# A change to a kernel

A Trainium2 kernel in raw Bass. Each change is traced through the code before it is run; then its result is given, and at the end why.

## The inputs

From the reference program:

~~~python
kernel_name = 'mk_prb_d1_jaxref_r4_1b7da6'
~~~

The reference program's inputs, by name, type and shape:

~~~text
L0_attn_hidden_states: float32 [1, 2048, 1024]
L0_attn_in_proj_w: float32 [10304, 1024]
L0_attn_conv_weight: float32 [6144, 4]
L0_attn_conv_bias: float32 [6144]
L0_attn_dt_bias: float32 [64]
L0_attn_A_log: float32 [64]
L0_attn_D: float32 [64]
L0_attn_norm_weight: float32 [4096]
L0_attn_out_proj_w: float32 [1024, 4096]
L0_ffn_W_base: float32 [1024, 1024]
L0_ffn_b_base: float32 [1024]
L0_ffn_W_router: float32 [8, 1024]
L0_ffn_A: float32 [8, 16, 1024]
L0_ffn_B: float32 [8, 1024, 16]
~~~

## The kernel

This version passes the check below. Parts that the changes do not touch are left out, as marked.

~~~python
import concourse.bass as bass
from concourse import mybir
from contextlib import ExitStack
F32 = mybir.dt.float32
F32R = mybir.dt.float32r
U32 = mybir.dt.uint32
ALU = mybir.AluOpType
ACT = mybir.ActivationFunctionType
L, DM, H, P, N, G = 2048, 1024, 64, 64, 128, 8
I = H * P
HPG = H // G
GC = I // G
TB = 512
NQ = L // TB
Q = 128
NC = TB // Q
KD = DM // 128
XT = GC // 128
NSET = XT + 2
KZ = GC // 128
OT = DM // 128
NE, RANK = 8, 16
# ... lines 23 to 26 left out
PER_G = 14
SLOTS = 1 + NSET + 10 + 6 * PER_G + 17 + 4
K_DT, K_FIRST = 0, 1
K_X = 11
K_OUT = 7
K_TAIL = 20
# ... lines 33 to 38 stand in the diff
S_STEPS = NC + 2
LN_STEPS = 4
CR_DENSE, CR_EVAC, CR_2, CR_Y = 4, 2, 2, 4
def layer_kernel(nc, x_tok, x_tr, w_slots, group_const, dt_bias, a_log, d_skip, b_base, lora_b, out_tr):
    ctx = ExitStack()
    with ctx:
        def sb(name, shape, dt=F32):
            return ctx.enter_context(nc.sbuf_tensor(name, shape, dt))
        def pb(name):
            return ctx.enter_context(nc.psum_tensor(name, [128, 512], F32))
        def sem(name):
            return ctx.enter_context(nc.semaphore(name))
        xn_hi = sb("xn_hi", [128, KD, TB], F32R)
        xn_lo = sb("xn_lo", [128, KD, TB], F32R)
        w_raw = [sb(f"w_raw{i}", [128, 1024]) for i in range(2)]
        w_hl = [sb(f"w_hl{i}", [128, 2, 2, 512], F32R) for i in range(2)]
        xT = [sb(f"xT{i}", [128, XT, TB]) for i in range(2)]
        BC = [sb(f"BC{i}", [128, 2, TB]) for i in range(2)]
        BT, CT = ([bc[:, i, :] for bc in BC] for i in range(2))
# ... lines 58 to 61 left out
        S_all = sb("S_all", [128, G, GC])
        S_cur = sb("S_cur", [128, GC])
        S_dec = sb("S_dec", [128, GC])
        acc = sb("acc", [128, OT, TB])
        z_hi = sb("z_hi", [128, XT, TB], F32R)
        z_lo = sb("z_lo", [128, XT, TB], F32R)
        z_t = sb("z_t", [128, XT, Q])
        x_ck = sb("x_ck", [128, GC])
        B_hi, B_lo = sb("B_hi", [128, N], F32R), sb("B_lo", [128, N], F32R)
# ... lines 71 to 77 stand in the diff
        xD = sb("xD", [128, GC])
        y = sb("y", [128, GC])
        yn = [sb(f"yn{i}", [128, GC]) for i in range(2)]
        ssq = sb("ssq", [128, 1])
        rstd = sb("rstd", [128, 2])
        cum_b = [sb(f"cum_b{i}", [128, HPG, Q]) for i in range(2)]
# ... lines 84 to 86 left out
        tok_g = sb("tok_g", [128, 5 * NC, HPG])
        D_all = sb("D_all", [128, H])
        D_g = sb("D_g", [128, HPG])
        consts = sb("consts", [128, G + 1, NCONST])
        const_g = sb("const_g", [128, NCONST])
        halo = sb("halo", [128, G + 1, NSET, 3])
        halo_in = sb("halo_in", [128, NSET, 3])
        halo_out = sb("halo_out", [128, NSET, 3])
        x_next = [t[:].rearrange("p a b -> p (a b)") for t in (BC[0], conv_us)] * 2
        ident = sb("ident", [128, 128])
# ... lines 97 to 103 stand in the diff
        stats = sb("stats", [128, NC, 2, 6])
        ln_sync = sb("ln_sync", [128, NC])
        mv = sb("mv", [128, NC, 2])
        ln_r = sb("ln_r", [128, NC, 2])
# ... lines 108 to 111 left out
        rw = sb("rw", [128, 3, NC, NE])
        t_v, t_e, t_p, t_r, t_z, t_z2, t_a = (t[:, 0:NC * H] for t in (dtx, wx, xD, y, yn[0], yn[1], x_ck))
        t_diff = x_ck[:, NC * H:2 * NC * H]
        tk_dt, tk_w, tk_ecum, tk_elast, tk_cum = (tok[:, NC * i:NC * (i + 1), :].rearrange("p c h -> p (c h)")
# ... lines 116 to 122 stand in the diff
        x_first, xn_first = token_tiles(acc), token_tiles(xT[0]) + token_tiles(gate)
        cum_dram = nc.dram_tensor("cum_scratch", [NC, H, Q], F32).ap()
# ... lines 125 to 130 stand in the diff
        const_made = sem("const_made")
        zeroed = sem("zeroed")
        const_vec = sem("const_vec")
        const_act = sem("const_act")
        raw_loaded = [sem("raw_loaded0"), sem("raw_loaded1")]
        w_stored = [[sem(f"w_stored{s}{h}") for h in range(2)] for s in range(2)]
        w_loaded = [[sem(f"w_loaded{s}{h}") for h in range(2)] for s in range(2)]
        hi_done = sem("hi_done")
        lo0_done = sem("lo0_done")
        lo1_done = sem("lo1_done")
        dense_done = sem("dense_done")
        evac_act = sem("evac_act")
        evac_dve = sem("evac_dve")
# ... lines 144 to 149 stand in the diff
        xn_lo_done = sem("xn_lo_done")
        dt_act = sem("dt_act")
# ... lines 152 to 168 left out
        s1 = sem("s1")
        ck_evac = sem("ck_evac")
        relu_done = sem("relu_done")
        exp_done = sem("exp_done")
        cbm_done = sem("cbm_done")
        bl_done = sem("bl_done")
        m_done = sem("m_done")
        xw_done = sem("xw_done")
        cs_hi = sem("cs_hi")
        cs_lo = sem("cs_lo")
        wx_hi_done = sem("wx_hi_done")
        wx_lo_done = sem("wx_lo_done")
        xd_done = sem("xd_done")
        sdec_done = sem("sdec_done")
        s_upd = sem("s_upd")
        s2 = sem("s2")
        st_done = sem("st_done")
        y_step = sem("y_step")
# ... lines 187 to 200 left out
        def ffn_n(q, j):
            return q * DVE_EV + ((G - 1) * OT + j + 1 + CR_EVAC)
        def tail_n(q, i):
            return q * DVE_EV + (G * OT + 1 + i + 1 + CR_EVAC)
        def grp(q, g):
# ... lines 206 to 211 stand in the diff
        block = ctx.enter_context(nc.Block())
        @block.sync
        def _(sp):
            def load_x(b, i, dst):
# ... lines 216 to 227 stand in the diff
            def block_body(q, first_block, last_block):
                def split_pairs(first, end, load=True):
                    with sp.Fori(first, end) as pair:
                        for s in range(2):
                            sp.wait_ge(lo0_done, pair * 2 + (s - 1))
                            sp.dma_start(w_split[bass.ds(pair * 4 + (2 * s - 4), 1)].rearrange("o p f -> (o p) f"),
                                         half(s, 0)).then_inc(w_stored[s][0], 16)
                            sp.wait_ge(lo1_done, pair * 2 + (s - 1))
                            sp.dma_start(w_split[bass.ds(pair * 4 + (2 * s - 3), 1)].rearrange("o p f -> (o p) f"),
                                         half(s, 1)).then_inc(w_stored[s][1], 16)
                            if load:
                                sp.dma_start(w_raw[s][:],
                                             w_slots[bass.ds(pair * 2 + s, 1)].rearrange("o p f -> (o p) f"))\
                                  .then_inc(raw_loaded[s], 16)
# ... lines 242 to 278 left out
            sp.wait_ge(out_stored, 16 + NQ * 64)
        @block.gpsimd
        def _(pool):
            pool.sem_inc(xd_done, 1)
            n_made = 0
            def made(ins):
                nonlocal n_made
                n_made += 1
                ins.then_inc(const_made, 1)
            made(nc.gpsimd.memset(ident[:], 0.0))
            made(nc.gpsimd.memset(causal[:], 1.0))
# ... lines 290 to 295 stand in the diff
            made(nc.gpsimd.affine_select(out=ident[:], in_=ident[:], compare_op=ALU.not_equal, fill=1.0, base=0,
# ... lines 297 to 303 stand in the diff
                                        ALU.subtract).then_inc(lo0_done, 1)
            def ln_inv(b, i):
                n = b * NC + i
                pool.wait_ge(ln_stat, n * LN_STEPS + LN_STEPS)
# ... lines 308 to 330 stand in the diff
                        pool.wait_ge(prep_done, q * PREPS + g + 2)
                    pool.wait_ge(y_step, n * 3 + CR_Y)
                    pool.wait_ge(ck_evac, n * 2 + 1)
                    nc.gpsimd.tensor_tensor(xD[:].rearrange("t (h p) -> t h p", h=HPG),
# ... lines 335 to 351 stand in the diff
                    pool.wait_ge(sq_done, n + 1 + 1)
                    nc.gpsimd.tensor_tensor(rstd[:, 0:1], ssq[:], eps_t[:, 0:1], ALU.add).then_inc(rstd_done, 1)
# ... lines 354 to 360 stand in the diff
                def group(g, p, first=False, last=False):
                    lo(g, k_gate(first, 0))
# ... lines 363 to 419 left out
        def _(act):
            act.sem_inc(evac_act, CR_EVAC)
            act.sem_inc(sq_done, 1)
            act.sem_inc(out_stored, 16)
            def split_hi(s, h):
                nc.scalar.activation(w_hl[s][:, h, 0, :], w_raw[s][:, 512 * h:512 * h + 512], ACT.Copy).then_inc(hi_done, 1)
            def ln_high(b, i, banks=ln_banks):
                for h in range(2):
                    act.wait_ge(lnT_done, b * (2 * NC) + (2 * i + h + 1))
# ... lines 429 to 440 stand in the diff
                n_dt = 0
                def dt_step(ins):
# ... lines 443 to 447 left out
                def split(g, k):
                    s, n = k % 2, g * (PER_G // 2) + (k // 2 + 1)
                    if first_block:
                        act.wait_ge(raw_loaded[s], (n + 1) * 16)
# ... lines 452 to 455 left out
                def ev_conv(g, k, j, b):
# ... lines 457 to 465 left out
                    nc.scalar.activation(conv_u[r], bank[b][:], ACT.Identity, bias=const_g[:, BIAS0 + j:BIAS0 + j + 1],
                                         scale=const_g[:, 4 * j + 3:4 * j + 4]).then_inc(evac_act, 1)
# ... lines 468 to 470 left out
                def ev_gate(g, first, j):
# ... lines 472 to 476 left out
                    else:
                        act.wait_ge(gate_done, grp(q, g) * XT + (j - 2 + 1))
# ... lines 479 to 481 left out
                    nc.scalar.activation(conv_u[j % 2], bank[b][:], ACT.Copy,
                                         scale=const_g[:, NORM0 + j:NORM0 + j + 1]).then_inc(evac_act, 1)
                def load_cum(g, c):
                    act.dma_start(cum_b[c % 2][:], cum_dram[c, bass.ds(g * HPG, HPG), :].unsqueeze(0)
                                  .broadcast_to([128, HPG, Q])).then_inc(cumb_loaded[c % 2], 16)
                def chunk_1(g, p, c, last=False):
                    n = chunk(q, g, c)
                    act.wait_ge(xd_done, n + 1)
                    act.wait_ge(s1, n * 2 + 1)
# ... lines 491 to 511 stand in the diff
                        load_cum(g + 1, c - 2)
                def mean_square(g, c):
                    n = chunk(q, g, c)
                    act.wait_ge(y_step, n * 3 + (3 + CR_Y))
                    nc.scalar.activation(xD[:], y[:], ACT.Square, scale=float(GC) ** -0.5,
                                         accum_out=ssq[:]).then_inc(sq_done, 1)
                def z_high(g, c):
                    act.wait_ge(z_done, chunk(q, g, c) * 2 + (1 + 4))
# ... lines 520 to 526 stand in the diff
                        tanh_conv(-1, j - 1)
                    ev_conv(-1, K_FIRST + j, j, (1 + j) % 2)
# ... lines 529 to 532 left out
                dt_step(nc.scalar.activation(t_e, t_e, ACT.Exp, scale=-1.0))
# ... lines 534 to 560 left out
                def router_copy():
                    act.wait_ge(wT_done, q + 1)
                    nc.scalar.activation(w_tok[:], pU[:], ACT.Copy).then_inc(w_tok_ready, 1)
                def group(g, p, first=False, last=False):
# ... lines 565 to 572 stand in the diff
                            ev_conv(g, K_X + j, j, (K_X + j) % 2)
                    def out_unit(m):
# ... lines 575 to 598 left out
                    z_high(g, 0)
                    if last:
                        router_copy()
                    chunk_1(g, p, 2, last)
# ... lines 603 to 618 stand in the diff
                        z_high(7, 3)
                        x_unit(8)
# ... lines 621 to 646 left out
                block_body(q, False, False)
            block_body(NQ - 1, False, True)
# ... lines 649 to 655 stand in the diff
                    if 2 * i + h >= len(banks):
                        pe.wait_ge(xn_lo_done, b * (2 * NC) + (2 * i + h - 4 + 1))
                    for t in range(4):
                        mm = nc.tensor.transpose(banks[(2 * i + h) % len(banks)][:, t * 128:(t + 1) * 128],
                                                 src[i][:, (4 * h + t) * 128:(4 * h + t + 1) * 128], ident[:])
                    mm.then_inc(lnT_done, 1)
            for i in range(NC):
                ln_transpose(0, i, xn_first, ln_banks_first)
            def block_body(q, first_block, last_block):
                def weights(g, k, h):
                    if first_block:
# ... lines 667 to 674 stand in the diff
                    nc.tensor.matmul(out, lhs[0], rhs[1], start=False, stop=False)
                    return nc.tensor.matmul(out, lhs[1], rhs[0], start=False, stop=stop)
                def in_unit(g, k, b, more=None):
                    for h in range(2):
                        weights(g, k, h)
                        for t in range(4 * h, 4 * h + 4):
                            mm = three(bank[b][:], w(k, t), (xn_hi[:, t, :], xn_lo[:, t, :]), t == 0,
                                       t == KD - 1 and more is None)
                        if h == 1 and more is not None:
                            mm = more()
                        mm.then_inc(dense_done, 1)
                def gate_unit(g, first, j):
                    k = k_gate(first, j)
                    pe.wait_ge(evac_act, act_n(q, g - 1, 8 + j) if j < 2 else act_n(q, g, j - 2))
                    in_unit(g, k, (k if first else k - 4) % 2)
                def x_unit(g, first, j):
                    if j >= 2:
                        pe.wait_ge(evac_act, act_n(q, g, 4 + j - 2))
                    elif first:
                        pe.wait_ge(evac_act, act_n(q, g, 2 + j))
                    else:
                        pe.wait_ge(evac_dve, out_n(q, g, 6 + j))
                    in_unit(g, K_X + j, (K_X + j) % 2)
# ... lines 698 to 706 left out
                def out_units(g, m, tail=False):
                    k = (K_TAIL if tail else K_OUT) + m
                    for h in range(2):
# ... lines 710 to 714 left out
                        else:
                            pe.wait_ge(evac_act, act_n(q, g, 2 + i))
                        if i == 0:
                            pe.wait_ge(z_done, chunk(q, g if tail else g - 1, 3) * 2 + (2 + 4))
                        weights(g, k, h)
                        b = ((K_TAIL if tail else 3) + i) % 2
                        for t in range(KZ):
                            mm = three(bank[b][:], w(k, 4 * h + t), (z_hi[:, t, :], z_lo[:, t, :]), t == 0, t == KZ - 1)
                        mm.then_inc(dense_done, 1)
                def chunk_1(g, c, p):
                    n = chunk(q, g, c)
                    cs = slice(c * Q, (c + 1) * Q)
                    if c == 0:
                        pe.wait_ge(post, post_n(q, g, NSET - 1))
                    for j in range(XT):
                        mm = nc.tensor.transpose(pX[:, j * 128:(j + 1) * 128], xT[p][:, j, cs], ident[:])
                    mm.then_inc(s1, 1)
                    nc.tensor.transpose(pCB[:, 0:N], BT[p][:, cs], ident[:])
# ... lines 733 to 741 stand in the diff
                        if h % 4 == 0:
# ... lines 743 to 754 stand in the diff
                def chunk_3(g, c):
                    n = chunk(q, g, c)
                    pe.wait_ge(z_done, n * 2 + (4 - 1))
                    pe.wait_ge(yn_done, n + 1)
                    for j in range(XT):
                        mm = nc.tensor.transpose(pD0[:, j * 128:(j + 1) * 128], yn[c % 2][:, j * 128:(j + 1) * 128], ident[:])
                    mm.then_inc(s3, 1)
                pe.wait_ge(xn_lo_done, q * (2 * NC) + 2 * NC)
                pe.wait_ge(evac_dve, q * DVE_EV + (-1 + CR_EVAC))
# ... lines 764 to 770 stand in the diff
                        pe.wait_ge(evac_dve, q * DVE_EV + (0 + CR_EVAC))
                    elif j == 1:
                        pe.wait_ge(evac_act, q * ACT_EV + (1 + CR_EVAC))
                    else:
                        pe.wait_ge(evac_act, act_n(q, -1, 4 + j - 2))
                    in_unit(0, K_FIRST + j, (1 + j) % 2)
# ... lines 777 to 784 stand in the diff
                        nc.tensor.matmul(pY[:, 0:NC * H], causal[:], t_a, start=True, stop=True)
                        nc.tensor.matmul(pY[:, NC * H:2 * NC * H], ones[:], t_a, start=True, stop=True)\
                            .then_inc(cum_done, 1)
                    if j == 4:
                        pe.wait_ge(dt_act, q * DT_ACT + 3)
                        for c in range(NC):
                            mm = nc.tensor.matmul(pU[0:H, c * Q:(c + 1) * Q], tok[:, 4 * NC + c, :], ident[:],
                                                  start=True, stop=True)
                        mm.then_inc(cumT_done, 1)
                def router_transpose():
                    pe.wait_ge(rt_dve, q * RT_DVE + RT_DVE)
                    pe.wait_ge(s_upd, grp(q, G - 1) * S_STEPS + (1 + 1 + 1))
                    for i in range(NC):
                        mm = nc.tensor.transpose(pU[:, i * 128:(i + 1) * 128], w_tok[:, i * 128:(i + 1) * 128], ident[:])
                    mm.then_inc(wT_done, 1)
# ... lines 800 to 868 left out
        def _(dve):
            for s, n in ((evac_dve, CR_EVAC), (xn_done, CR_2), (y_step, CR_Y), (z_done, 4), (s_upd, 1)):
                dve.sem_inc(s, n)
            def lo_second_half(s, n):
                dve.wait_ge(hi_done, n)
                nc.vector.tensor_tensor(w_hl[s][:, 1, 1, :], w_raw[s][:, 512:1024], w_hl[s][:, 1, 0, :].bitcast(F32),
                                        ALU.subtract).then_inc(lo1_done, 1)
            def ln_stats(b, i, src=x_next):
                dve.wait_ge(x_loaded[i], (b + 1) * 16)
                for h in range(2):
                    nc.vector.bn_stats(stats[:, i, h, :], src[i][:, 512 * h:512 * h + 512]).then_inc(ln_stat, 1)
                dve.wait_ge(ln_stat, (b * NC + i) * LN_STEPS + 2)
# ... lines 881 to 891 stand in the diff
                    dve.wait_ge(xn_hi_done, b * (2 * NC) + (2 * i + h + 1))
                    cols = slice(i * 128, (i + 1) * 128)
                    nc.vector.tensor_tensor(xn_lo[:, 4 * h:4 * h + 4, cols],
# ... lines 895 to 921 stand in the diff
                return tok_g[:, kind * NC + c, :].unsqueeze(2).broadcast_to([128, HPG, P])
            def block_body(q, first_block, last_block):
# ... lines 924 to 939 left out
                def conv_taps(g, j):
# ... lines 941 to 946 left out
                    dve.wait_ge(evac_act, act_n(q, g, 4 + j))
                    nc.vector.tensor_copy(halo_out[:, j, :], conv_in[r][:, TB:TB + 3])
                    for t in range(3):
                        dve.wait_ge(taps, n + t + 1)
                        nc.vector.scalar_tensor_tensor(out=conv_u[r], in0=conv_in[r][:, t:t + TB],
                                                       scalar=const_g[:, 4 * j + t:4 * j + t + 1], in1=conv_u[r],
                                                       op0=ALU.mult, op1=ALU.add).then_inc(taps, 1)
                def silu(g, j, p):
                    dve.wait_ge(tanh_done, post_n(q, g + 1, j))
                    dst = xT[p][:, j, :] if j < XT else (BT, CT)[j - XT][p]
                    nc.vector.scalar_tensor_tensor(out=dst, in0=conv_in[j % 2][:, 0:TB], scalar=1.0, in1=conv_u[j % 2],
                                                   op0=ALU.add, op1=ALU.mult).then_inc(post, 1)
                def gate_tile(g, j, first):
                    if j == 0 and not first:
                        dve.wait_ge(z_done, chunk(q, g - 1, 3) * 2 + (1 + 4))
                    dve.wait_ge(evac_act, act_n(q, g, j))
                    nc.vector.scalar_tensor_tensor(out=gate[:, j, :], in0=conv_in[j % 2][:, 0:TB], scalar=1.0,
# ... lines 964 to 976 stand in the diff
                    n = chunk(q, g, c)
# ... lines 978 to 986 stand in the diff
                    dve.wait_ge(y_step, n * 3 + (1 + CR_Y))
                    nc.vector.tensor_tensor(y[:], y[:], pY[:], ALU.add).then_inc(y_step, 1)
                    dve.wait_ge(xd_done, n + 1 + 1)
                    dve.wait_ge(y_step, n * 3 + (2 + CR_Y))
                    nc.vector.tensor_tensor(y[:], y[:], xD[:], ALU.add).then_inc(y_step, 1)
                def normalize(g, c):
                    n = chunk(q, g, c)
# ... lines 994 to 1003 stand in the diff
                        dve.wait_ge(gate_done, grp(q, g) * XT + XT)
                    dve.wait_ge(s3, n + 1)
                    nc.vector.tensor_tensor(z_t[:], pD0[:].rearrange("p (j t) -> p j t", j=XT),
                                            gate[:, :, c * Q:(c + 1) * Q], ALU.mult).then_inc(z_done, 1)
                def gated_lo(g, c):
                    n = chunk(q, g, c)
# ... lines 1010 to 1021 left out
                def ffn_evac(j):
# ... lines 1023 to 1025 left out
                    if j == 0:
                        dve.wait_ge(w_tok_ready, q + 1)
                        nc.vector.tensor_tensor(w_tok[:], w_tok[:], bank[b][:], ALU.mult).then_inc(evac_dve, 1)
                    else:
                        nc.vector.scalar_tensor_tensor(out=acc[:, j - 1, :], in0=bank[b][:], scalar=bb[:, j - 1:j],
                                                       in1=acc[:, j - 1, :], op0=ALU.add, op1=ALU.add).then_inc(evac_dve, 1)
                def prep(g):
                    nc.vector.tensor_scalar(tok_g[:], tok[:, :, bass.ds(g * HPG, HPG)], 1.0, None, ALU.mult)
                    nc.vector.tensor_scalar(D_g[:], D_all[:, bass.ds(g * HPG, HPG)], 1.0, None, ALU.mult)
                    nc.vector.tensor_scalar(const_g[:], consts[:, bass.ds(g + 1, 1), :].rearrange("p a c -> p (a c)"),
                                            1.0, None, ALU.mult)
                    nc.vector.tensor_scalar(halo[:, bass.ds(g, 1), :, :].rearrange("p a j t -> p (a j t)"),
                                            halo_out[:].rearrange("p j t -> p (j t)"), 1.0, None, ALU.mult)
# ... lines 1039 to 1048 stand in the diff
                nc.vector.tensor_copy(const_g[:], consts[:, 0, :])
                nc.vector.tensor_copy(halo_in[:], halo[:, 0, :, :]).then_inc(prep_done, 1)
                def by_head(t):
                    return t.rearrange("p (c h) -> p c h", c=NC)
                rows = pD0[:, 0:NC * (H + NE)].rearrange("p (i e) -> p i e", i=NC)
                dve.wait_ge(lg_done, q + 1)
                dt_step(nc.vector.tensor_tensor(by_head(t_v), rows[:, :, 0:H], dtb[:].unsqueeze(1).broadcast_to([128, NC, H]),
                                                ALU.add), wait=False)
# ... lines 1057 to 1138 left out
                    def x_unit(j):
                        x_low(j)
                        x_conv(j)
# ... lines 1142 to 1324 left out
~~~

## The check

Each version is built for the chip and then run in the instruction-level simulator with its race detector on. The run must end, and the outputs must be finite and agree with the reference within bounds. A version can fail by a data race, a semaphore race, a deadlock, NaN or inf, wrong values, a read of memory that it has not written, or a refusal by the build. The simulator fills memory that was never written with NaN and refuses most reads of bytes that still belong to an earlier tile.

## Change 1, to the kernel above

~~~diff
--- before.py
+++ after.py
@@ -33,6 +33,7 @@
 def k_gate(g_is_0, j):
     return (7 if g_is_0 else 3) + j
 NO_GROUP = -1
+N_MADE = 16
 ACT_EV = 1 + NSET + G * XT + (G - 1) * NSET
 DVE_EV = (G - 1) * OT + (1 + OT) + OT
 PREPS = G + 1
@@ -71,7 +72,6 @@
         C_hi, C_lo = sb("C_hi", [128, Q], F32R), sb("C_lo", [128, Q], F32R)
         S_hi, S_lo = sb("S_hi", [128, GC], F32R), sb("S_lo", [128, GC], F32R)
         wx_hi, wx_lo = sb("wx_hi", [128, GC], F32R), sb("wx_lo", [128, GC], F32R)
-        CBm = sb("CBm", [128, Q])
         E = sb("E", [128, HPG, Q])
         dtx = sb("dtx", [128, GC])
         wx = sb("wx", [128, GC])
@@ -97,7 +97,8 @@
         causal = sb("causal", [128, 128])
         ones = sb("ones", [128, 128])
         iota = sb("iota", [128, NE])
-        eps_t = sb("eps_t", [128, 2])
+        eps_t = sb("eps_t", [128, 3])
+        ln_b = sb("ln_b", [128, NC, 2])
         dtb = sb("dtb", [128, H])
         A_neg = sb("A_neg", [128, H])
         bb = sb("bb", [128, OT])
@@ -116,7 +117,8 @@
                                                   for i in range(5))
         t_cumT = z_t[0:H].rearrange("p j t -> p (j t)")
         E_flat = E[:].rearrange("p h t -> p (h t)")
-        dtT = xT[0][:, XT - 1, :]
+        DT = H + NE
+        dtT = xT[0][0:DT, XT - 1, :]
         def token_tiles(t):
             return [t[:, 2 * i:2 * i + 2, :].rearrange("p a b -> p (a b)") for i in range(t.shape[1] // 2)]
         xn_next = token_tiles(xT[0]) * 2
@@ -125,6 +127,7 @@
         w_split = nc.dram_tensor("w_split", [2 * SLOTS, 128, 1024], F32).ap()
         bank = [pb("dense0"), pb("dense1")]
         pX, pCB, pD0, pU, pY, pS = pb("pX"), pb("pCB"), pb("pD0"), pb("pU"), pb("pY"), pb("pS")
+        CBm = pCB[:, N + Q:N + 2 * Q]
         ln_banks = [pCB, pX, pU, pY]
         ln_banks_first = ln_banks + [pD0, pS] + bank
         const_loaded = sem("const_loaded")
@@ -144,6 +147,7 @@
         x_loaded = [sem(f"x_loaded{i}") for i in range(NC)]
         ln_stat = sem("ln_stat")
         ln_rstd = sem("ln_rstd")
+        ln_bias = sem("ln_bias")
         xn_done = sem("xn_done")
         lnT_done = sem("lnT_done")
         xn_hi_done = sem("xn_hi_done")
@@ -206,6 +210,18 @@
             return q * G + g
         def chunk(q, g, c):
             return q * (G * NC) + g * NC + c
+        def carry_n(q, g, c, first_block):
+            if first_block:
+                return g * (NC - 1) + c
+            return chunk(q, g, c) + (1 - G)
+        def dec_n(q, g, c, first_block, last_block):
+            if first_block or last_block:
+                return q * (G * NC) - (G if last_block else 0) + g * (NC - 1) + (c + (1 if last_block else 0))
+            return chunk(q, g, c) + (1 - G)
+        def upd_n(q, g, c, last_block):
+            if last_block:
+                return q * (G * NC) + g * (NC - 1) + (c + 1)
+            return chunk(q, g, c) + 1
         def post_n(q, g, j):
             return q * (G * NSET) + g * NSET + (j + 1)
         DT_ACT, DT_DVE, RT_DVE = 7, 19, 19
@@ -216,12 +232,10 @@
                 sp.dma_start(dst[i], x_tok[bass.ds(b * TB + i * 128, 128), :]).then_inc(x_loaded[i], 16)
             def half(s, h):
                 return w_hl[s][:, h, :, :].rearrange("p a b -> p (a b)").bitcast(F32)
-            load_x(0, 0, x_first)
-            load_x(0, 1, x_first)
-            sp.dma_start(w_raw[0][:], w_slots[0]).then_inc(raw_loaded[0], 16)
-            load_x(0, 2, x_first)
-            load_x(0, 3, x_first)
-            sp.dma_start(w_raw[1][:], w_slots[1]).then_inc(raw_loaded[1], 16)
+            for i in range(NC):
+                load_x(0, i, x_first)
+            for s in range(2):
+                sp.dma_start(w_raw[s][:], w_slots[s]).then_inc(raw_loaded[s], 16)
             for t, src in ((consts, group_const), (D_all, d_skip), (bb, b_base), (lora_sb, lora_b),
                            (dtb, dt_bias), (A_neg, a_log)):
                 sp.dma_start(t[:], src).then_inc(const_loaded, 16)
@@ -290,6 +304,7 @@
             made(nc.gpsimd.memset(ones[:], 1.0))
             made(nc.gpsimd.memset(eps_t[:, 0:1], EPS))
             made(nc.gpsimd.memset(eps_t[:, 1:2], -0.5))
+            made(nc.gpsimd.memset(eps_t[:, 2:3], -1.0))
             for e in range(NE):
                 made(nc.gpsimd.memset(iota[:, e:e + 1], float(e)))
             pool.wait_ge(const_made, n_made)
@@ -297,7 +312,9 @@
                                          pattern=[[-1, 128]], channel_multiplier=1))
             made(nc.gpsimd.affine_select(out=causal[:], in_=causal[:], compare_op=ALU.is_ge, fill=0.0, base=0,
                                          pattern=[[1, 128]], channel_multiplier=-1))
-            assert n_made == 15
+            assert n_made == N_MADE
+            for t in (halo, halo_out):
+                nc.gpsimd.memset(t[:], 0.0).then_inc(zeroed, 1)
             def lo_first_half(s, n):
                 pool.wait_ge(hi_done, n)
                 nc.gpsimd.tensor_tensor(w_hl[s][:, 0, 1, :], w_raw[s][:, 0:512], w_hl[s][:, 0, 0, :].bitcast(F32),
@@ -308,23 +325,31 @@
                 nc.gpsimd.tensor_tensor(ln_r[:, i, 0:1], mv[:, i, 1:2], eps_t[:, 0:1], ALU.add).then_inc(ln_rstd, 1)
                 pool.wait_ge(ln_rstd, n * 2 + 1)
                 nc.gpsimd.tensor_tensor(ln_r[:, i, 1:2], ln_r[:, i, 0:1], eps_t[:, 1:2], ALU.pow).then_inc(ln_rstd, 1)
-            ln_inv(0, 0)
-            ln_inv(0, 1)
+            def lo_second_half(s, n):
+                pool.wait_ge(hi_done, n)
+                nc.gpsimd.tensor_tensor(w_hl[s][:, 1, 1, :], w_raw[s][:, 512:1024], w_hl[s][:, 1, 0, :].bitcast(F32),
+                                        ALU.subtract).then_inc(lo1_done, 1)
+            def ln_inv_and_bias(i):
+                pool.wait_ge(ln_stat, i * LN_STEPS + LN_STEPS)
+                nc.gpsimd.tensor_tensor(ln_r[:, i, 0:1], mv[:, i, 1:2], eps_t[:, 0:1], ALU.add).then_inc(ln_rstd, 1)
+                nc.gpsimd.tensor_tensor(ln_b[:, i, 0:1], mv[:, i, 0:1], eps_t[:, 2:3], ALU.mult).then_inc(ln_bias, 1)
+                pool.wait_ge(ln_rstd, i * 2 + 1)
+                nc.gpsimd.tensor_tensor(ln_r[:, i, 1:2], ln_r[:, i, 0:1], eps_t[:, 1:2], ALU.pow).then_inc(ln_rstd, 1)
+                pool.wait_ge(ln_rstd, i * 2 + 2)
+                pool.wait_ge(ln_bias, i * 2 + 1)
+                nc.gpsimd.tensor_tensor(ln_b[:, i, 1:2], ln_b[:, i, 0:1], ln_r[:, i, 1:2], ALU.mult).then_inc(ln_bias, 1)
+            for i in range(NC):
+                ln_inv_and_bias(i)
             for s in range(2):
                 lo_first_half(s, 2 * s + 1)
-            ln_inv(0, 2)
-            ln_inv(0, 3)
-            for t in (halo, halo_out, S_all):
-                nc.gpsimd.memset(t[:], 0.0).then_inc(zeroed, 1)
+                lo_second_half(s, 2 * s + 2)
             def block_body(q, first_block, last_block):
                 def lo(g, k):
                     if first_block:
                         lo_first_half(k % 2, g * (2 * PER_G) + (2 * (k + 2) + 1))
                 def lo_both(g, k):
                     lo(g, k)
-                    pool.wait_ge(hi_done, g * (2 * PER_G) + (2 * (k + 2) + 2))
-                    nc.gpsimd.tensor_tensor(w_hl[k % 2][:, 1, 1, :], w_raw[k % 2][:, 512:1024],
-                                            w_hl[k % 2][:, 1, 0, :].bitcast(F32), ALU.subtract).then_inc(lo1_done, 1)
+                    lo_second_half(k % 2, g * (2 * PER_G) + (2 * (k + 2) + 2))
                 def chunk_pre(g, p, c):
                     n = chunk(q, g, c)
                     if c == 0:
@@ -335,17 +360,22 @@
                                             x_ck[:].rearrange("t (h p) -> t h p", h=HPG),
                                             D_g[:].unsqueeze(2).broadcast_to([128, HPG, P]), ALU.mult)\
                         .then_inc(xd_done, 1)
+                    if first_block and c == 0:
+                        return
                     pool.wait_ge(s_upd, grp(q, g) * S_STEPS + (c + 1 + 1))
-                    nc.gpsimd.tensor_tensor(S_dec[:].rearrange("n (h p) -> n h p", h=HPG),
-                                            S_cur[:].rearrange("n (h p) -> n h p", h=HPG),
-                                            tok_g[:, 3 * NC + c, :].unsqueeze(2).broadcast_to([128, HPG, P]), ALU.mult)\
-                        .then_inc(sdec_done, 1)
-                    pool.wait_ge(cs_hi, n + 1)
+                    if not (last_block and c == NC - 1):
+                        nc.gpsimd.tensor_tensor(S_dec[:].rearrange("n (h p) -> n h p", h=HPG),
+                                                S_cur[:].rearrange("n (h p) -> n h p", h=HPG),
+                                                tok_g[:, 3 * NC + c, :].unsqueeze(2).broadcast_to([128, HPG, P]), ALU.mult)\
+                            .then_inc(sdec_done, 1)
+                    pool.wait_ge(cs_hi, carry_n(q, g, c, first_block))
                     for lo_part, raw, hi_part in ((C_lo, CT[p][:, c * Q:(c + 1) * Q], C_hi), (S_lo, S_cur[:], S_hi)):
                         ins = nc.gpsimd.tensor_tensor(lo_part[:], raw, hi_part[:].bitcast(F32), ALU.subtract)
                     ins.then_inc(cs_lo, 1)
                 def wx_low(g, c):
-                    pool.wait_ge(wx_hi_done, chunk(q, g, c) + 1)
+                    if last_block and c == NC - 1:
+                        return
+                    pool.wait_ge(wx_hi_done, upd_n(q, g, c, last_block))
                     nc.gpsimd.tensor_tensor(wx_lo[:], wx[:], wx_hi[:].bitcast(F32), ALU.subtract).then_inc(wx_lo_done, 1)
                 def inv_rms(g, c):
                     n = chunk(q, g, c)
@@ -354,7 +384,6 @@
                     pool.wait_ge(rstd_done, n * 2 + 1)
                     nc.gpsimd.tensor_tensor(rstd[:, 1:2], rstd[:, 0:1], eps_t[:, 1:2], ALU.pow).then_inc(rstd_done, 1)
                 if first_block:
-                    pool.wait_ge(lo1_done, 2)
                     lo_both(0, K_DT)
                     for j in range(NSET):
                         lo_both(0, K_FIRST + j)
@@ -429,12 +458,24 @@
                     nc.scalar.activation(xn_hi[:, 4 * h:4 * h + 4, i * 128:(i + 1) * 128],
                                          banks[(2 * i + h) % len(banks)][:].rearrange("p (k t) -> p k t", k=4), ACT.Copy)\
                         .then_inc(xn_hi_done, 1)
-            for i in range(NC):
-                if i < 2:
-                    act.wait_ge(raw_loaded[i], 16)
-                    split_hi(i, 0)
-                    split_hi(i, 1)
-                ln_high(0, i, ln_banks_first)
+            def ln_apply_first(i):
+                act.wait_ge(ln_bias, i * 2 + 2)
+                nc.scalar.activation(xn_first[i], x_first[i], ACT.Identity, bias=ln_b[:, i, 1:2], scale=ln_r[:, i, 1:2])\
+                    .then_inc(xn_done, 1)
+            def split_first(s):
+                act.wait_ge(raw_loaded[s], 16)
+                split_hi(s, 0)
+                split_hi(s, 1)
+            ln_apply_first(0)
+            ln_apply_first(1)
+            ln_high(0, 0, ln_banks_first)
+            ln_apply_first(2)
+            ln_high(0, 1, ln_banks_first)
+            ln_apply_first(3)
+            ln_high(0, 2, ln_banks_first)
+            split_first(0)
+            ln_high(0, 3, ln_banks_first)
+            split_first(1)
             act.wait_ge(const_loaded, 96)
             nc.scalar.activation(A_neg[:], A_neg[:], ACT.Exp).then_inc(const_act, 1)
             def block_body(q, first_block, last_block):
@@ -491,21 +532,24 @@
                     nc.scalar.activation(x_ck[:], pX[:], ACT.Copy).then_inc(ck_evac, 1)
                     act.wait_ge(s1, n * 2 + 2)
                     nc.scalar.activation(B_hi[:], pCB[:, 0:N], ACT.Copy).then_inc(ck_evac, 1)
-                    nc.scalar.activation(C_hi[:], CT[p][:, c * Q:(c + 1) * Q], ACT.Copy)
+                    if not (first_block and c == 0):
+                        nc.scalar.activation(C_hi[:], CT[p][:, c * Q:(c + 1) * Q], ACT.Copy)
                     act.wait_ge(cumb_loaded[c % 2], (q * (2 * G) + g * 2 + (c // 2 + 1)) * 16)
                     for h in range(HPG):
                         ins = nc.scalar.activation(E[:, h, :], cum_b[c % 2][:, h, :], ACT.Relu, scale=-1.0,
                                                    bias=tok_g[:, 4 * NC + c, h:h + 1])
                         if h % 4 == 3:
                             ins.then_inc(relu_done, 1)
-                    act.wait_ge(s_upd, grp(q, g) * S_STEPS + (c + 1 + 1))
-                    nc.scalar.activation(S_hi[:], S_cur[:], ACT.Copy).then_inc(cs_hi, 1)
+                    if not (first_block and c == 0):
+                        act.wait_ge(s_upd, grp(q, g) * S_STEPS + (c + 1 + 1))
+                        nc.scalar.activation(S_hi[:], S_cur[:], ACT.Copy).then_inc(cs_hi, 1)
                     for h in range(2):
                         act.wait_ge(relu_done, n * 2 + (h + 1))
                         nc.scalar.activation(E_flat[:, 512 * h:512 * h + 512], E_flat[:, 512 * h:512 * h + 512], ACT.Exp,
                                              scale=-1.0).then_inc(exp_done, 1)
-                    act.wait_ge(xw_done, n * 2 + 2)
-                    nc.scalar.activation(wx_hi[:], wx[:], ACT.Copy).then_inc(wx_hi_done, 1)
+                    if not (last_block and c == NC - 1):
+                        act.wait_ge(xw_done, n * 2 + 2)
+                        nc.scalar.activation(wx_hi[:], wx[:], ACT.Copy).then_inc(wx_hi_done, 1)
                     if c < 2:
                         load_cum(g, c + 2)
                     elif not last:
@@ -520,7 +564,7 @@
                     nc.scalar.activation(z_hi[:, :, c * Q:(c + 1) * Q], z_t[:], ACT.Copy).then_inc(zhi_done, 1)
                 split(0, K_DT)
                 act.wait_ge(dense_done, dense_n(q, 0, K_DT, 1))
-                nc.scalar.activation(dtT, bank[0][:], ACT.Copy).then_inc(evac_act, 1)
+                nc.scalar.activation(dtT, bank[0][0:DT, :], ACT.Copy).then_inc(evac_act, 1)
                 def first_unit(j):
                     split(0, K_FIRST + j)
                     if j >= 1:
@@ -565,8 +609,10 @@
                     def gate_unit(j):
                         split(g, k_gate(first, j))
                         ev_gate(g, first, j)
-                    def x_unit(j):
+                    def x_unit(j, z=None):
                         split(g, K_X + j)
+                        if z is not None:
+                            z_high(g, z)
                         if not last:
                             if j >= 1:
                                 tanh_conv(g, j - 1)
@@ -603,16 +649,18 @@
                     x = [2, 4, 4, 6, 6] if first else [0, 3, 4, 6, 7] if last else [0, 2, 3, 5, 6]
                     for j in range(x[0], x[1]):
                         x_unit(j)
-                    z_high(g, 1)
+                    if x[1] == x[2]:
+                        z_high(g, 1)
                     for j in range(x[1], x[2]):
-                        x_unit(j)
+                        x_unit(j, 1 if j == x[1] else None)
                     mean_square(g, 2)
                     chunk_1(g, p, 3, last)
                     for j in range(x[2], x[3]):
                         x_unit(j)
-                    z_high(g, 2)
+                    if x[3] == x[4]:
+                        z_high(g, 2)
                     for j in range(x[3], x[4]):
-                        x_unit(j)
+                        x_unit(j, 2 if j == x[3] else None)
                     mean_square(g, 3)
                     if last:
                         x_unit(7)
@@ -649,7 +697,7 @@
         @block.tensor
         def _(pe):
             pe.sem_inc(dense_done, CR_DENSE)
-            pe.wait_ge(const_made, 15)
+            pe.wait_ge(const_made, N_MADE)
             def ln_transpose(b, i, src=xn_next, banks=ln_banks):
                 pe.wait_ge(xn_done, b * NC + (i + 1 + CR_2))
                 for h in range(2):
@@ -667,8 +715,8 @@
                         pe.wait_ge(lo0_done if h == 0 else lo1_done, g * PER_G + (k + 1))
                     else:
                         pe.wait_ge(w_loaded[k % 2][h], load_n(q, g, k) * 16)
-                def w(k, t):
-                    cols = slice(t % 4 * 128, t % 4 * 128 + 128)
+                def w(k, t, rows=128):
+                    cols = slice(t % 4 * 128, t % 4 * 128 + rows)
                     return (w_hl[k % 2][:, t // 4, 0, cols], w_hl[k % 2][:, t // 4, 1, cols])
                 def three(out, lhs, rhs, start, stop):
                     nc.tensor.matmul(out, lhs[0], rhs[0], start=start, stop=False)
@@ -733,9 +781,11 @@
                     nc.tensor.matmul(pCB[:, N:N + Q], BT[p][:, cs], CT[p][:, cs], start=True, stop=True).then_inc(s1, 1)
                 def chunk_2(g, c, p):
                     n = chunk(q, g, c)
-                    pe.wait_ge(cs_lo, n + 1)
-                    pe.wait_ge(y_step, n * 3 - 2 + CR_Y)
-                    three(pS[:], (C_hi[:], C_lo[:]), (S_hi[:], S_lo[:]), True, True).then_inc(s2, 1)
+                    carried = not (first_block and c == 0)
+                    if carried:
+                        pe.wait_ge(cs_lo, carry_n(q, g, c, first_block))
+                        pe.wait_ge(y_step, n * 3 - 2 + CR_Y)
+                        three(pS[:], (C_hi[:], C_lo[:]), (S_hi[:], S_lo[:]), True, True).then_inc(s2, 1)
                     pe.wait_ge(y_step, n * 3 + (0 + CR_Y))
                     pe.wait_ge(xw_done, n * 2 + 1)
                     for h in range(HPG):
@@ -743,12 +793,14 @@
                             pe.wait_ge(m_done, n * 2 + (h // 4 + 1))
                         mm = nc.tensor.matmul(pY[:, h * P:(h + 1) * P], E[:, h, :], dtx[:, h * P:(h + 1) * P],
                                               start=True, stop=True)
-                    mm.then_inc(s2, 1)
+                    mm.then_inc(s2, 1 if carried else 2)
                 def chunk_2b(g, c, after_router=False):
                     n = chunk(q, g, c)
+                    if last_block and c == NC - 1:
+                        return
                     pe.wait_ge(bl_done, n + 1)
-                    pe.wait_ge(wx_lo_done, n + 1)
-                    pe.wait_ge(s_upd, grp(q, g) * S_STEPS + (c + 1 + 1))
+                    pe.wait_ge(wx_lo_done, upd_n(q, g, c, last_block))
+                    pe.wait_ge(s_upd, grp(q, g) * S_STEPS + (c + 1 + (0 if first_block and c == 0 else 1)))
                     if after_router:
                         pe.wait_ge(w_tok_ready, q + 1)
                     three(pU[:], (B_hi[:], B_lo[:]), (wx_hi[:], wx_lo[:]), True, True).then_inc(st_done, 1)
@@ -764,7 +816,7 @@
                 weights(0, K_DT, 0)
                 weights(0, K_DT, 1)
                 for t in range(KD):
-                    mm = three(bank[0][:], w(K_DT, t), (xn_hi[:, t, :], xn_lo[:, t, :]), t == 0, t == KD - 1)
+                    mm = three(bank[0][0:DT, :], w(K_DT, t, DT), (xn_hi[:, t, :], xn_lo[:, t, :]), t == 0, t == KD - 1)
                 mm.then_inc(dense_done, 2)
                 for j in range(NSET):
                     if j == 0:
@@ -777,8 +829,8 @@
                     if j == 0:
                         pe.wait_ge(evac_act, q * ACT_EV + (1 + CR_EVAC))
                         for i in range(NC):
-                            mm = nc.tensor.matmul(pD0[:, i * (H + NE):(i + 1) * (H + NE)], dtT[:, i * 128:(i + 1) * 128],
-                                                  ident[:, 0:H + NE], start=True, stop=True)
+                            mm = nc.tensor.matmul(pD0[:, i * DT:(i + 1) * DT], dtT[:, i * 128:(i + 1) * 128],
+                                                  ident[0:DT, 0:DT], start=True, stop=True)
                         mm.then_inc(lg_done, 1)
                     if j == 3:
                         pe.wait_ge(dt_dve, q * DT_DVE + 17)
@@ -881,11 +933,11 @@
                 nc.vector.tensor_tensor(ln_sync[:, i:i + 1], stats[:, i, 0, 1:2], stats[:, i, 1, 1:2], ALU.add)\
                     .then_inc(ln_stat, 1)
                 nc.vector.bn_aggr(mv[:, i, :], stats[:, i, :, :].rearrange("p a b -> p (a b)")).then_inc(ln_stat, 1)
-            def ln_apply(b, i, src=x_next, dst=xn_next):
-                if i >= 2 and dst is xn_next:
+            def ln_apply(b, i):
+                if i >= 2:
                     dve.wait_ge(lnT_done, b * (2 * NC) + (2 * (i - 2) + 2))
                 dve.wait_ge(ln_rstd, (b * NC + i) * 2 + 2)
-                nc.vector.tensor_scalar(dst[i], src[i], mv[:, i, 0:1], ln_r[:, i, 1:2],
+                nc.vector.tensor_scalar(xn_next[i], x_next[i], mv[:, i, 0:1], ln_r[:, i, 1:2],
                                         ALU.subtract, ALU.mult).then_inc(xn_done, 1)
             def ln_low(b, i, banks=ln_banks):
                 for h in range(2):
@@ -895,27 +947,17 @@
                                             banks[(2 * i + h) % len(banks)][:].rearrange("p (k t) -> p k t", k=4),
                                             xn_hi[:, 4 * h:4 * h + 4, cols].bitcast(F32), ALU.subtract)\
                         .then_inc(xn_lo_done, 1)
-            ln_stats(0, 0, x_first)
-            ln_stats(0, 1, x_first)
-            ln_apply(0, 0, x_first, xn_first)
-            ln_stats(0, 2, x_first)
-            ln_apply(0, 1, x_first, xn_first)
-            ln_stats(0, 3, x_first)
-            ln_apply(0, 2, x_first, xn_first)
-            ln_apply(0, 3, x_first, xn_first)
-            lo_second_half(0, 2)
-            ln_low(0, 0, ln_banks_first)
-            ln_low(0, 1, ln_banks_first)
-            lo_second_half(1, 4)
-            ln_low(0, 2, ln_banks_first)
-            ln_low(0, 3, ln_banks_first)
+            for i in range(NC):
+                ln_stats(0, i, x_first)
+            for i in range(NC):
+                ln_low(0, i, ln_banks_first)
             dve.wait_ge(const_loaded, 96)
             nc.vector.tensor_scalar(consts[:], consts[:], 0.5, None, ALU.mult).then_inc(const_vec, 1)
             dve.wait_ge(const_act, 1)
             nc.vector.tensor_scalar(A_neg[:], A_neg[:], -1.0, None, ALU.mult).then_inc(const_vec, 1)
-            dve.wait_ge(const_made, 15)
+            dve.wait_ge(const_made, N_MADE)
             dve.wait_ge(const_vec, 2)
-            dve.wait_ge(zeroed, 3)
+            dve.wait_ge(zeroed, 2)
             def heads(t):
                 return t.rearrange("t (h p) -> t h p", h=HPG)
             def per_head(kind, c):
@@ -964,13 +1006,16 @@
                                                    in1=conv_u[j % 2], op0=ALU.add, op1=ALU.mult).then_inc(gate_done, 1)
                 def chunk_1(g, c):
                     n = chunk(q, g, c)
+                    updates = not (last_block and c == NC - 1)
                     if c == 0:
                         dve.wait_ge(prep_done, q * PREPS + g + 2)
-                    dve.wait_ge(ck_evac, n * 2 + 1)
-                    nc.vector.tensor_tensor(heads(dtx[:]), heads(x_ck[:]), per_head(0, c), ALU.mult).then_inc(xw_done, 1)
-                    nc.vector.tensor_tensor(heads(wx[:]), heads(x_ck[:]), per_head(1, c), ALU.mult).then_inc(xw_done, 1)
+                    dve.wait_ge(s1, n * 2 + 1)
+                    nc.vector.tensor_tensor(heads(dtx[:]), heads(pX[:]), per_head(0, c), ALU.mult)\
+                        .then_inc(xw_done, 1 if updates else 2)
+                    if updates:
+                        nc.vector.tensor_tensor(heads(wx[:]), heads(pX[:]), per_head(1, c), ALU.mult).then_inc(xw_done, 1)
                     dve.wait_ge(ck_evac, n * 2 + 2)
-                    nc.vector.tensor_tensor(CBm[:], pCB[:, N:N + Q], causal[:], ALU.mult).then_inc(cbm_done, 1)
+                    nc.vector.tensor_tensor(CBm, pCB[:, N:N + Q], causal[:], ALU.mult).then_inc(cbm_done, 1)
                     nc.vector.tensor_tensor(B_lo[:], pCB[:, 0:N], B_hi[:].bitcast(F32), ALU.subtract).then_inc(bl_done, 1)
                     dve.wait_ge(cbm_done, n + 1)
                 def masked(g, c):
@@ -978,9 +1023,14 @@
                     for h in range(2):
                         dve.wait_ge(exp_done, n * 2 + (h + 1))
                         nc.vector.tensor_tensor(E[:, 4 * h:4 * h + 4, :], E[:, 4 * h:4 * h + 4, :],
-                                                CBm[:].unsqueeze(1).broadcast_to([128, 4, Q]), ALU.mult).then_inc(m_done, 1)
+                                                CBm.unsqueeze(1).broadcast_to([128, 4, Q]), ALU.mult).then_inc(m_done, 1)
                 def chunk_2(g, c):
                     n = chunk(q, g, c)
+                    if first_block and c == 0:
+                        dve.wait_ge(s2, n * 2 + 2)
+                        dve.wait_ge(xd_done, n + 1 + 1)
+                        nc.vector.tensor_tensor(y[:], pY[:], xD[:], ALU.add).then_inc(y_step, 3)
+                        return
                     dve.wait_ge(s2, n * 2 + 1)
                     nc.vector.tensor_tensor(heads(y[:]), heads(pS[:]), per_head(2, c), ALU.mult).then_inc(y_step, 1)
                     dve.wait_ge(s2, n * 2 + 2)
@@ -994,10 +1044,16 @@
                     dve.wait_ge(rstd_done, n * 2 + 2)
                     nc.vector.tensor_scalar(yn[c % 2][:], y[:], rstd[:, 1:2], None, ALU.mult).then_inc(yn_done, 1)
                 def state(g, c):
-                    n = chunk(q, g, c)
-                    dve.wait_ge(sdec_done, n + 1)
-                    dve.wait_ge(st_done, n + 1)
-                    nc.vector.tensor_tensor(S_cur[:], S_dec[:], pU[:], ALU.add).then_inc(s_upd, 1)
+                    if last_block and c == NC - 1:
+                        return
+                    dve.wait_ge(st_done, upd_n(q, g, c, last_block))
+                    if first_block and c == 0:
+                        dve.wait_ge(s_upd, grp(q, g) * S_STEPS + 1)
+                        nc.vector.tensor_copy(S_cur[:], pU[:]).then_inc(s_upd, 2)
+                        return
+                    dve.wait_ge(sdec_done, dec_n(q, g, c, first_block, last_block))
+                    nc.vector.tensor_tensor(S_cur[:], S_dec[:], pU[:], ALU.add)\
+                        .then_inc(s_upd, 3 if last_block and c == NC - 2 else 1)
                 def gated(g, c):
                     n = chunk(q, g, c)
                     if c == 0:
@@ -1039,10 +1095,14 @@
                     nc.vector.tensor_scalar(halo_in[:].rearrange("p j t -> p (j t)"),
                                             halo[:, bass.ds(g + 1, 1), :, :].rearrange("p a j t -> p (a j t)"),
                                             1.0, None, ALU.mult).then_inc(prep_done, 1)
+                    if first_block:
+                        return
                     dve.wait_ge(s_upd, grp(q, g) * S_STEPS + 1)
                     nc.vector.tensor_scalar(S_cur[:], S_all[:, bass.ds(g, 1), :].rearrange("p a c -> p (a c)"),
                                             1.0, None, ALU.mult).then_inc(s_upd, 1)
                 def save_state(g):
+                    if last_block:
+                        return
                     dve.wait_ge(s_upd, grp(q, g) * S_STEPS + (5 + 1))
                     nc.vector.tensor_scalar(S_all[:, bass.ds(g, 1), :].rearrange("p a c -> p (a c)"), S_cur[:],
                                             1.0, None, ALU.mult).then_inc(s_upd, 1)
~~~

### Trace

1. The diff in order.
- `N_MADE = 16`. The SBUF tensor `CBm` goes and becomes `pCB[:, 256:384]`.
- `eps_t` gets a third column; `ln_b` and `ln_bias` are new.
- `dtT` shrinks to 72 rows.
- `carry_n`, `dec_n` and `upd_n` are new.
- SP loads all x tiles before both `w_raw`.
- Pool: -1 constant, two zeroing memsets, no `S_all` memset, `ln_inv_and_bias`, `lo_second_half`; S_dec, cs_lo and wx_lo are skipped at some chunks.
- ACT: `ln_apply_first`, skips of C_hi, S_hi and wx_hi, `z_high` after `split`.
- PE: 72-wide dt unit, skips in `chunk_2` and `chunk_2b`.
- DVE: first LN apply and initial splits removed, dtx and wx read `pX`, shorter `chunk_2`, `state`, `prep`, `save_state`.

2. Constants. Pool makes ident, causal, ones, three eps columns and eight iota columns: 14, then two affine_selects: 16. `eps_t` is read after `pool.wait_ge(const_made, n_made)` at 14. `zeroed` gets 2 and DVE waits for 2. The counts agree.

3. First layer norm. Per tile, `ln_stat` rises by 2+1+1 = 4. Pool computes var+eps and -mean, waits `ln_rstd` 2i+1, takes the power, waits 2i+2 and `ln_bias` 2i+1, and multiplies. ACT waits `ln_bias` 2i+2, so both scale and bias exist. r*x - mean*r is the earlier formula. `ln_rstd` still gains 8 in total, matching the next block's `(b * NC + i) * 2 + 2`.

4. Can PE's `xn_done` wait at 3 be met by ACT's increments without DVE's credit of 2? ACT's first increment depends on DVE's statistics, issued after `dve.sem_inc`. The credit is therefore ordered first.

5. Initial splits. `hi_done` reaches 1,2 for slot 0 and 3,4 for slot 1; Pool waits 1,2,3,4 in that order. ACT issues `split_first(0)` before `ln_high(0, 3)`; its own wait is for the raw load. DVE no longer takes part. No cycle appears, and the removed `lo1_done` wait joined two engines that are now one.

6. dt unit. Output partitions 0:72, stationary columns 128t to 128t+72. The transpose matmul contracts 72 rows with `ident[0:72, 0:72]`, giving the same 72 columns. ACT copies exactly the written rows. Nothing unwritten is read.

7. Carry counts. Block 0, group 0: carries at c=1,2,3 give 1,2,3; group 7 ends at 24. Block 1 begins at `chunk + 1 - 8` = 25. Block 3, c=0: 96+1-8 = 89, after 24+32+32 = 88. `dec_n` for block 3 is 96-8+1 = 89; with three per group, group 1 begins at 92. `upd_n` for block 3 is 97,98,99, then 100. The producers' skips match each formula.

8. `s_upd`. Block 0: credit 1, c=0 adds 2 giving 3, c=1..3 reach 6, save reaches 7. Pool and ACT wait 3 at c=1, which holds. Middle block: load, four updates, save: six. Block 3: load 1, c=0 and 1 add 2, c=2 adds 3: six. The c=3 wait is base+5, met by base+7. `y_step` gains 3 and `s2` gains 2 on the short first chunk; `xw_done` gains 2 at the short last one.

9. `S_cur` in block 0, c=0: `tensor_copy` drops the sdec wait. Do readers from the previous group remain? `st_done` follows PE's earlier `chunk_2`, whose `cs_lo` wait covers S_hi and S_lo. The previous `state` had waited for S_dec. `S_all` is saved in block 0 before later blocks load it; block 0's prep returns before the load.

10. Block 3, c=3 has no `state`. Can the next prep overwrite `S_cur` under S_lo? Prep overwrites `tok_g`, which `chunk_2(g, 3)` reads, so a sound schedule has it after that; `chunk_2` waits s2, and PE waited `cs_lo`. The unprinted call order leaves this on dataflow grounds.

11. CBm in PSUM. The multiply has one PSUM input (`pCB`) and one SBUF input; `masked` has E in SBUF and CBm in PSUM; both stay within one PSUM input, and the write is fp32. Columns 256:384 lie outside the 0:256 that PE's `chunk_1` writes. PE's next `pCB` transpose follows `chunk_2`'s wait on `m_done` n*2+2, after the last CBm read. ACT's B_hi read precedes `ck_evac` n*2+2, on which DVE waits. That bank is ordered, also when c=3 skips `chunk_2b` and its `bl_done` wait, since B_lo precedes `masked` on DVE.

12. dtx and wx from `pX`. DVE now waits `s1` n*2+1 instead of `ck_evac` n*2+1, while ACT copies `pX` to `x_ck` on the same `s1`. Bytes: both only read, and PE's next `pX` write follows `m_done`, behind both DVE reads; ACT's copy precedes the exp that feeds `m_done`. So no read-write race exists. Bank: the Trainium skill's PSUM page says ScalarE and VectorE reads of one bank and quadrant at once also collide. Nothing orders these two. Whether the check's detector counts read against read is not shown; the values themselves agree.

13. wx write-after-read: the dropped ACT wait had covered wx_hi of the previous chunk. `state(c)` waits `st_done`, which needs wx_lo and thus wx_hi; its place before the next `chunk_1` lies in unprinted lines.

14. `z_high` after `split`. Middle x=[0,2,3,5,6]: units 2 and 5 carry z 1 and 2. Last [0,3,4,6,7]: units 3 and 6. First: equal bounds, direct calls. Each z is called once. A cycle would need the weight two slots back to wait for this z; the deciding calls are left out and the printed lines show none.

15. Weighing. Counts, first writes and operand rules close. The riskiest new access is the pair of unordered `pX` reads in step 12: its bytes are guarded by `m_done`, but the bank is shared by two readers. If the detector treats reads alone as harmless, the version is expected to pass; a bank conflict is the main alternative.

Verdict before the run: it passes the check (chance of passing: 64 in 100).

### Result

The version failed with a data race.

~~~text
PsumBankConflict: PSUM bank conflict (core 0): DVE READ(pX) and the earlier Activation READ(pX) both use PSUM bank 2, partitions 0-31, and nothing orders them: the earlier instruction is Activation instruction #70 and engine DVE is only synchronized with Activation instructions through #67.
Prior Instruction I-2401 : ACT Activation wait:S[s1]>=1 out=[dt.float32@x_ck_set:[[512, 128], [1, 512]]] in=[dt.float32@pX_set:[[512, 128], [1, 512]], 0, 1, 0] func=ActivationFunctionType.Copy  update:S[ck_evac]++1
Current Instruction I-15306 : DVE TensorTensor wait:S[s1]>=1 out=[dt.float32@dtx_set:[[512, 128], [1, 512]]] in=[dt.float32@pX_set:[[512, 128], [1, 512]], dt.float32@tok_g_set:[[160, 128], [1, 8], [0, 64]]] op=AluOpType.mult  update:S[xw_done]++1
~~~

## Trying a fix

Step 12 found this: Activation instruction #70 and the DVE TensorTensor both read pX, bank 2, after `s1` >= 1, while DVE knows Activation only through #67. DVE needs ACT's completed copy; restoring its `ck_evac` wait supplies that and keeps the direct `pX` operands.

~~~diff
--- before.py
+++ after.py
@@ -1010,5 +1010,5 @@
                     if c == 0:
                         dve.wait_ge(prep_done, q * PREPS + g + 2)
-                    dve.wait_ge(s1, n * 2 + 1)
+                    dve.wait_ge(ck_evac, n * 2 + 1)
                     nc.vector.tensor_tensor(heads(dtx[:]), heads(pX[:]), per_head(0, c), ALU.mult)\
                         .then_inc(xw_done, 1 if updates else 2)
~~~

`ck_evac` n*2+1 is reached when ACT's `pX` copy completes, and that copy itself waits for `s1`, so both DVE reads follow PE's writes and ACT's read. It also places the previous `wx_hi` read before the new `wx` write. No count or allocation changes, and the same wait stood in the passing version. The remaining risk is a fault hidden behind this one, chiefly the CBm region in `pCB`, a skipped carry or the left-out call order. Chance of passing: 85 in 100.

The patched version passed the check.

The run confirms that waiting for `ck_evac` at `n * 2 + 1` cures the reported conflict, and no second fault appeared in the check; the patched version was not run on a chip. The patch adds no more order than the two reads need. It gives up the overlap of DVE's `pX` read with ACT's copy, while the direct `pX` operands stay. The change's other hunks passed only together, so none is proven alone.

## Why change 1 failed

The rule that decides the case: two engines may not use one PSUM bank and partition group unordered, even if both only read. The checker's message states it, and the Trainium skill's page "PSUM — Partial Sum Buffer" gives the same rule for the chip. Before the change DVE read `x_ck`, so ACT alone read `pX` here.

A chip could be harmed: the same page measured `PSUM_COLLISION`, status 1004 and wrong data when such reads overlap. This kernel on a chip: not run.

The trace in hindsight. Step 12 had the cause and step 15 discarded it. Step 12 wrote "Nothing orders these two" and recalled that read against read collides, then left open whether the detector counts it. Step 15 forecast a pass "If the detector treats reads alone as harmless", an assumption with no support. The skill's stated bank rule pointed to a failure, the check runs with a race detector on, and nothing printed there exempts two reads.

Step 12's phrase "the values themselves agree" also claims too much: the skill page measured wrong data from colliding readers, so it holds only when the reads do not overlap.

Steps 11 and 12 say that PE's next write follows `m_done`, which needs the unprinted order of chunk calls. Step 13's sentence on `dtx` rests on the same unprinted order and does not say so. The recounted semaphore sums in steps 2, 7 and 8 hold.

To carry over. When a change makes a second engine read a PSUM tile directly instead of its SBUF copy, check that both reads follow PE's write and that a wait orders the two reads, in either order. Unordered reads by two engines of one bank and quadrant are already a conflict.
